# A change to a kernel

A Trainium2 kernel in raw Bass. Each change is traced through the code before it is run; then its result is given, and at the end why.

## The inputs

From the reference program:

~~~python
kernel_name = 'mk_macaron_d1_jaxref_r8_90a7e0'
_drawn_inputs = setup_inputs
def setup_inputs(seed: int=0):
    np.random.seed(seed)
    _w = jnp.asarray
    def _L0_attn_setup():
        import jax, jax.numpy as jnp
        import numpy as np
        N_HEAD = 16
        EPS = 1e-05
        ROPE_BASE = 10000.0
        key = jax.random.key(seed)
        ks = jax.random.split(key, 6)
        B, T, C = (2, 256, 128)
        s = 0.02
        return {'x': jax.random.normal(ks[0], (B, T, C), dtype=jnp.float32), 'wq': jax.random.normal(ks[1], (C, C), dtype=jnp.float32) * s, 'wk': jax.random.normal(ks[2], (C, C), dtype=jnp.float32) * s, 'wv': jax.random.normal(ks[3], (C, C), dtype=jnp.float32) * s, 'wproj': jax.random.normal(ks[4], (C, C), dtype=jnp.float32) * s, 'g_rms': jnp.ones((C // N_HEAD,), dtype=jnp.float32)}
    _L0_attn_in = _L0_attn_setup()
    def _L0_ffn_setup():
        import jax, jax.numpy as jnp
        import numpy as np
        D_MODEL, D_FF, N_EXP = (128, 512, 8)
        key = jax.random.key(seed)
        ks = jax.random.split(key, 8)
        s = lambda fan_in: 1.0 / np.sqrt(fan_in)
        x = jax.random.normal(ks[0], (4, 256, D_MODEL), dtype=jnp.float32)
        Wr = jax.random.uniform(ks[1], (N_EXP, D_MODEL), jnp.float32, -s(D_MODEL), s(D_MODEL))
        br = jax.random.uniform(ks[2], (N_EXP,), jnp.float32, -s(D_MODEL), s(D_MODEL))
        W1 = jax.random.uniform(ks[3], (N_EXP, D_FF, D_MODEL), jnp.float32, -s(D_MODEL), s(D_MODEL))
        b1 = jax.random.uniform(ks[4], (N_EXP, D_FF), jnp.float32, -s(D_MODEL), s(D_MODEL))
        W2 = jax.random.uniform(ks[5], (N_EXP, D_MODEL, D_FF), jnp.float32, -s(D_FF), s(D_FF))
        b2 = jax.random.uniform(ks[6], (N_EXP, D_MODEL), jnp.float32, -s(D_FF), s(D_FF))
        return {'x': x, 'Wr': Wr, 'br': br, 'W1': W1, 'b1': b1, 'W2': W2, 'b2': b2}
    _L0_ffn_in = _L0_ffn_setup()
    _d = {'L0_attn_x': _L0_attn_in['x'], 'L0_attn_wq': _L0_attn_in['wq'], 'L0_attn_wk': _L0_attn_in['wk'], 'L0_attn_wv': _L0_attn_in['wv'], 'L0_attn_wproj': _L0_attn_in['wproj'], 'L0_attn_g_rms': _L0_attn_in['g_rms'], 'L0_ffn_Wr': _L0_ffn_in['Wr'], 'L0_ffn_br': _L0_ffn_in['br'], 'L0_ffn_W1': _L0_ffn_in['W1'], 'L0_ffn_b1': _L0_ffn_in['b1'], 'L0_ffn_W2': _L0_ffn_in['W2'], 'L0_ffn_b2': _L0_ffn_in['b2']}
    _x0 = _d['L0_attn_x']
    _d['L0_attn_x'] = jax.random.normal(jax.random.fold_in(jax.random.key(seed), 1), (16, 256, 128), dtype=_x0.dtype)
    del _x0
    return _d
def setup_inputs(seed=0):
    import zlib
    import numpy as np
    out = dict(_drawn_inputs(seed))
    spreads = {'L0_attn_g_rms': (1.0, 0.6)}
    factors = {'L0_attn_wq': 6.196, 'L0_attn_wk': 8.0, 'L0_attn_wv': 5.443, 'L0_attn_wproj': 5.307}
    for name, (base, spread) in spreads.items():
        noise = np.random.default_rng([zlib.crc32(name.encode()), seed]).standard_normal(out[name].shape)
        drawn = base * np.exp(spread * noise) if base else spread * noise
        out[name] = jnp.asarray(drawn.astype(out[name].dtype))
    for name, factor in factors.items():
        out[name] = (out[name] * factor).astype(out[name].dtype)
    return out
~~~

## The kernel

This version passes the check below. Parts that the changes do not touch are left out, as marked.

~~~python
import concourse.bass as bass
from concourse import mybir
from contextlib import ExitStack
import numpy as np
P = 128
SEQ_TILES = 2
N_SEQ = 16
N_TILES = N_SEQ * SEQ_TILES
T = SEQ_TILES * P
N_HEAD = 16
HD = P // N_HEAD
N_EXP = 8
D_FF = 512
FC = D_FF // P
EPS = 1e-5
S_TILES = N_TILES + N_EXP - 1
CH = 4
N_CHUNK = N_TILES // CH
GH = 4
N_GRP = N_HEAD // GH
R_XS = 7
R_WS = 3
R_YS = 4
LEAD = 5
SPLIT = 3 * HD
R_QK = 8
R_V = 5
MAX_LEAD = 6
QKT_LEAD = 7
FIRST = -20
N_LOT = 1 + N_CHUNK
ROW = P + 3
CAP = N_TILES * P + P
R_X2 = 15
ROUTE_LOTS = ((0, 16), (16, 26), (26, 32))
POOL_NORM_AT = 42
POOL_LOGITS_AT = 45
NORM_AT = {57: 1}
INVERSE_AT = {44: 0, 57: 1}
LOGITS_AT = {58: 1}
HOT_AT = {46: 0, 58: 1}
PICK_AT = {47: 0, 59: 1}
SEEN_AT = {48: 0, 59: 1}
RANK_AT = {49: 0, 60: 1}
PLACE_AT = {50: 0, 60: 1}
TABLE_AT = 61
FULL = ROUTE_LOTS[1][1] - N_EXP + 1
TAIL = 65
DRAIN_FIRST = {1: (65,)}
DRAIN_SECOND = {2: (66, 67), 3: (68,)}
LAST = {"norm": 4, "inverse": 5, "logits": 5, "hot": 6, "seen": 7, "rank": 9, "place": 8, "ends": 9, "table": 10}
XN4_LATE = -2
HIGH_AT = {-12: 0, -5: 1}
GATHER_STEP = [-14, -14, -10, -10, -9, -5, -3, -1, -6, -3, -2, 1, 2, 5, 6, 9, 10, 13, 14, 17, 18, 21, 22, 25]
def program(nc, x, wqkvT, wpT, g_rms, wrT, br, w1T, b1, w2T, b2,
            ident, before, ones, expert_rank, tile_start, rope_cos, rope_sin, out):
    F32, F32R, I32, BF16 = mybir.dt.float32, mybir.dt.float32r, mybir.dt.int32, mybir.dt.bfloat16
    ALU, ACT, AX = mybir.AluOpType, mybir.ActivationFunctionType, mybir.AxisListType.X
    ds = bass.ds
    rows = nc.dram_tensor("rows", [N_TILES * P, P + 2], F32).ap()
    slots = nc.dram_tensor("slots", [N_EXP * CAP + P, ROW], F32).ap()
    mid = nc.dram_tensor("mid", [S_TILES * P, P], F32).ap()
    x_tiles = x.rearrange("(j p) d -> p j d", p=P)
    row_tiles = rows.rearrange("(j p) d -> p j d", p=P)
    ctx = ExitStack()
    with ctx:
        def sb(name, shape, dt=F32):
            return ctx.enter_context(nc.sbuf_tensor(name, shape, dt))
        def pb(name, shape=(P, 512), dt=F32):
            return ctx.enter_context(nc.psum_tensor(name, list(shape), dt))
        def sem(name):
            return ctx.enter_context(nc.semaphore(name))
        XX = sb("XX", [P, N_TILES, ROW])
        X, Rstd, NegMr, Id = XX[:, :, 0:P], XX[:, :, P], XX[:, :, P + 1], XX[:, :, P + 2].bitcast(I32)
        XN = sb("XN", [P, 2 * SEQ_TILES, P])
        Sent = sb("Sent", [P, ROW])
        W2 = sb("W2", [P, N_EXP * D_FF])
        B2 = sb("B2", [P, N_EXP * P])
        B1rows = sb("B1rows", [N_EXP * FC, P])
        B1T = sb("B1T", [P, N_EXP * FC])
        Wqkv = sb("Wqkv", [P, 3 * P + N_EXP])
        WrC = Wqkv[:, 2 * P:2 * P + N_EXP]
        Wp = sb("Wp", [P, P + N_EXP])
        WpT = sb("WpT", [P, P])
        Unit = sb("Unit", [P, P])
        Wr = sb("Wr", [P, N_EXP])
        Br = sb("Br", [P, N_EXP])
        I = sb("I", [P, P])
        Before = sb("Before", [P, P])
        Ones = sb("Ones", [P, P])
        Rank = sb("Rank", [P, N_EXP])
        Start = sb("Start", [P, S_TILES])
        Region = sb("Region", [P, N_EXP])
        G8 = sb("G8", [P, HD])
        Cos = sb("Cos", [P, SEQ_TILES, HD])
        Sin = sb("Sin", [P, SEQ_TILES, HD])
        RopeA = sb("RopeA", [P, SEQ_TILES, 2, HD])
        RopeB = sb("RopeB", [P, SEQ_TILES, 2, HD])
        St = sb("St", [P, N_TILES, 6])
        Mean = sb("Mean", [P, N_TILES])
        Dm = sb("Dm", [P, N_TILES])
        Var = sb("Var", [P, N_TILES])
        LnVar = sb("LnVar", [P, N_TILES])
        Std = sb("Std", [P, N_TILES])
        XnT = sb("XnT", [P, 2, T])
        Lg = sb("Lg", [P, N_TILES, N_EXP])
        Hot = sb("Hot", [P, N_TILES, N_EXP])
        Seen = sb("Seen", [P, N_TILES, N_EXP])
        Mx = sb("Mx", [P, N_TILES])
        OneCol = sb("OneCol", [P, N_TILES])
        Base = sb("Base", [P, N_EXP])
        Pad = sb("Pad", [P, N_EXP])
        PadI = sb("PadI", [P, N_EXP], I32)
        End = sb("End", [P, N_EXP])
        SlotF = sb("SlotF", [P, N_TILES])
        SlotI = sb("SlotI", [P, N_TILES], I32)
        ExpC = sb("ExpC", [P, S_TILES, N_EXP])
        ExpF = sb("ExpF", [P, S_TILES])
        ExpI = sb("ExpI", [P, S_TILES], I32)
        Exp2I = sb("Exp2I", [P, S_TILES], I32)
        OffF = sb("OffF", [P, S_TILES])
        OffI = sb("OffI", [P, S_TILES], I32)
        Counts = sb("Counts", [P, N_EXP])
        SentI = sb("SentI", [P, N_EXP], I32)
        Gap = sb("Gap", [P, N_EXP])
        Done = sb("Done", [P, N_EXP + 1])
        Run = sb("Run", [P, len(ROUTE_LOTS), N_EXP])
        Place = sb("Place", [P, N_TILES, N_EXP])
        Mod = sb("Mod", [P, N_TILES], I32)
        Div = sb("Div", [P, N_TILES], I32)
        ModF = sb("ModF", [P, N_TILES])
        DivF = sb("DivF", [P, N_TILES])
        Col = sb("Col", [P, P], BF16)
        TileCol = sb("TileCol", [P, S_TILES], BF16)
        FromEnd = sb("FromEnd", [P, N_TILES], BF16)
        Row = sb("Row", [P, 1])
        AtCol = sb("AtCol", [P, N_TILES, P], BF16)
        AtTile = sb("AtTile", [P, N_TILES, S_TILES], BF16)
        Ids = sb("Ids", [P, N_TILES, 2, S_TILES], BF16)
        TokLo = sb("TokLo", [P, S_TILES])
        TokF = sb("TokF", [P, S_TILES])
        TokI = sb("TokI", [P, S_TILES], I32)
        Xs = sb("Xs", [P, R_XS, ROW])
        Xs2 = AtCol[:].rearrange("p j d -> p (j d)").bitcast(F32)[:, 0:R_X2 * ROW].rearrange("p (u r) -> p u r", r=ROW)
        Xr = sb("Xr", [P, 2, P])
        Pt = sb("Pt", [P, 2, GH, SEQ_TILES, T])
        XsT = sb("XsT", [P, 2, P])
        Ws = sb("Ws", [P, R_WS, D_FF])
        W1 = sb("W1", [P, N_EXP * D_FF])
        Bs = sb("Bs", [P, 2, FC])
        HsT = sb("HsT", [P, 2, FC, P])
        Ys = sb("Ys", [P, R_YS, P])
        QkRaw = sb("QkRaw", [P, 2, SEQ_TILES, 2 * P + N_EXP])
        Vg = sb("Vg", [P, R_V, SEQ_TILES, N_GRP, GH * 32 + HD + 1])
        Sq = sb("Sq", [P, 2, 2, SEQ_TILES, P])
        XT = Sq[:].rearrange("p u q t d -> p u (q t d)")
        Ss = sb("Ss", [P, 2, SEQ_TILES * 2 * N_HEAD])
        Rr = sb("Rr", [P, 2, SEQ_TILES * 2 * N_HEAD])
        Rot = sb("Rot", [P, 2, 2, SEQ_TILES, P])
        RotB = sb("RotB", [P, 2, SEQ_TILES, P])
        Rn = sb("Rn", [P, 2, SEQ_TILES * 2 * N_HEAD, HD])
        Zero = sb("Zero", [P, HD])
        HL = sb("HL", [P, 2, 2, SEQ_TILES, N_HEAD, 4, HD], F32R)
        QkT = sb("QkT", [P, R_QK, 2, T], F32R)
        Smax = sb("Smax", [P, 2, SEQ_TILES, P])
        NmaxT = sb("NmaxT", [P, 2, T], F32R)
        YuT = sb("YuT", [P, N_GRP, T])
        Rden = sb("Rden", [P, SEQ_TILES * N_HEAD // 2, 2])
        Yn = sb("Yn", [P, SEQ_TILES, P])
        YnT = sb("YnT", [P, T])
        PS = pb("PS", [P, 8, 512])
        x_in = [sem(f"x_in{c}") for c in range(N_CHUNK)]
        turn_in = sem("turn_in")
        route_in = sem("route_in")
        b1_in = sem("b1_in")
        w_in = sem("w_in")
        wp_in = sem("wp_in")
        step_done = sem("step_done")
        stats_done = sem("stats_done")
        tables_ready = sem("tables_ready")
        ln_var = sem("ln_var")
        ln_log = sem("ln_log")
        ln_rstd = sem("ln_rstd")
        ln_shift = sem("ln_shift")
        wr_sum = sem("wr_sum")
        unit_ready = sem("unit_ready")
        wr_centred = sem("wr_centred")
        wpT_ps = sem("wpT_ps")
        wpT_ready = sem("wpT_ready")
        wpr_ps = sem("wpr_ps")
        wpr_ready = sem("wpr_ready")
        std_ready = sem("std_ready")
        logit_in = sem("logit_in")
        xr_ready = sem("xr_ready")
        x2_in = [sem(f"x2_in{u}") for u in range(R_X2)]
        sent_out = sem("sent_out")
        sent_ready = sem("sent_ready")
        lot_out = [sem(f"lot_out{i}") for i in range(len(ROUTE_LOTS))]
        lot_ready = sem("lot_ready")
        lg_terms = sem("lg_terms")
        lg_ready = sem("lg_ready")
        offs_ready = sem("offs_ready")
        xnT_ps = sem("xnT_ps")
        xnT_ready = sem("xnT_ready")
        logits_ps = sem("logits_ps")
        totals_ready = sem("totals_ready")
        counts_ps = sem("counts_ps")
        slots_ready = sem("slots_ready")
        at_col = sem("at_col")
        at_tile = sem("at_tile")
        ids_ready = sem("ids_ready")
        tok_ps = sem("tok_ps")
        tok_ready = sem("tok_ready")
        rows_out = [sem(f"rows_out{c}") for c in range(N_CHUNK)]
        b1_ps = sem("b1_ps")
        b1_ready = sem("b1_ready")
        b2_ready = sem("b2_ready")
        xs_in = [sem(f"xs_in{u}") for u in range(R_XS)]
        ws_ready = sem("ws_ready")
        xsT_ps = sem("xsT_ps")
        xsT_ready = sem("xsT_ready")
        bs_ready = sem("bs_ready")
        xb_ready = sem("xb_ready")
        h_ps = sem("h_ps")
        hA_ready = sem("hA_ready")
        hB_ready = sem("hB_ready")
        y_ps = sem("y_ps")
        y_ready = sem("y_ready")
        y_kept = [sem(f"y_kept{u}") for u in range(R_YS)]
        y_out = [sem(f"y_out{u}") for u in range(R_YS)]
        mid_in = [sem(f"mid_in{i}") for i in range(N_LOT + 1)]
        lot_stats = sem("lot_stats")
        lot_terms = sem("lot_terms")
        xn_seq = sem("xn_seq")
        filled6 = sem("filled6")
        emptied6 = sem("emptied6")
        filled7 = sem("filled7")
        emptied7 = sem("emptied7")
        ss_sum = sem("ss_sum")
        ss_ready = sem("ss_ready")
        ln_ready = sem("ln_ready")
        rr_ready = sem("rr_ready")
        rot_terms = sem("rot_terms")
        rot_ready = sem("rot_ready")
        rn_ready = sem("rn_ready")
# ... lines 246 to 255 left out
        N_ALL = N_SEQ * N_GRP
        N_CONST = 15
        END = N_ALL + 5
        LOT = [None, slice(0, 2), slice(2, CH)] + [slice(CH * c, CH * c + CH) for c in range(1, N_CHUNK)]
        LN = [slice(0, N_TILES)] + LOT[1:] + [slice(a, b) for a, b in ROUTE_LOTS]
        STATS_AT = {(-15, -4, 1)[c - 1] if c < 4 else 8 * c - 26: c + 2 for c in range(1, N_CHUNK)}
        ROOT_AT = {(-14, -3, 2)[c - 1] if c < 4 else 8 * c - 23: c + 2 for c in range(1, N_CHUNK)}
        POOL_LOTS = 6
        EARLY = 8
        GATHER_AT = {}
        for j in range(EARLY, N_TILES):
            GATHER_AT.setdefault(GATHER_STEP[j - EARLY], []).append(j)
        FILL = {-18: 40, -16: 1, -14: 4, -13: 0, -12: 3, -10: 4, -9: 3, -8: 3, -7: 4, -6: 3, -5: 2, -4: 2, -3: 1, -2: 2, -1: 1}
        def lot(j):
            return 1 if j < 2 else 2 + j // CH if j >= CH else 2
        HIGH, LOW = ((0, slice(0, 3, 2)), (1, slice(0, 2))), ((0, 1), (1, 2))
        def group(m):
            return 0 <= m < N_ALL
        def seq(n, lead):
            b, r = divmod(n + lead, N_GRP)
            return b if r == 0 and 0 <= b < N_SEQ else -1
        def score_bank(m, pair):
            return 4 if pair else 0 if m % 2 and group(m + MAX_LEAD) else 2
        def max_bank(m, pair):
            return 2 * ((m + pair) % 2)
        use6, use7 = {}, {}
        for n in range(FIRST, END):
# ... lines 283 to 292 left out
            if group(n + QKT_LEAD):
                use7["qkT", n + QKT_LEAD] = len(use7) + 1
            if n in RANK_AT:
                use7["rank", RANK_AT[n]] = len(use7) + 1
        use7["rank", len(ROUTE_LOTS) - 1] = len(use7) + 1
        def xt_bank(n):
            return n % 2 if n < S_TILES else 0
        def y_bank(n):
            return 6 + n % 2 if n < S_TILES else 1
        def tile_expert(k, t):
            return (Exp2I if k and t >= FULL else ExpI)[0:1, t:t + 1]
        def count(first, n, u):
            return len([t for t in range(first, n + 1) if t % R_YS == u])
# ... lines 306 to 339 left out
            def fetch_tile(t):
                n = S_TILES + t
                if t >= R_X2:
                    sp.wait_ge(y_out[(n - R_X2) % R_YS], 16 * count(S_TILES, n - R_X2, (n - R_X2) % R_YS))
                first = sp.value_load(OffI[0:1, t:t + 1], min_val=0, max_val=N_EXP * CAP)
                sp.dma_start(Xs2[:, t % R_X2, :], slots[ds(first, P), :]).then_inc(x2_in[t % R_X2], 16)
# ... lines 346 to 362 left out
        def _(pool):
# ... lines 364 to 395 left out
            def place(i, j):
                if j == ROUTE_LOTS[i][0]:
                    pool.wait_ge(lot_ready, i + 1)
                pool.indirect_dma_start(
                    slots, bass.IndirectOffsetOnAxis(ap=SlotI[:, j:j + 1], axis=0),
                    XX[:, j, :], None,
                    bounds_check=N_EXP * CAP - 1, oob_is_err=False).then_inc(lot_out[i], 16)
            def scatter(t):
                n = S_TILES + t
                pool.wait_ge(y_ready, n + 1)
                pool.indirect_dma_start(
                    out, bass.IndirectOffsetOnAxis(ap=Xs2[:, t % R_X2, P + 2:P + 3].bitcast(I32), axis=0),
                    Ys[:, n % R_YS, :], None,
                    bounds_check=N_TILES * P - 1, oob_is_err=False).then_inc(y_out[n % R_YS], 16)
            def fetch(j):
                pool.indirect_dma_start(
                    X[:, j, :], None, mid,
                    bass.IndirectOffsetOnAxis(ap=SlotI[:, j:j + 1], axis=0),
                    bounds_check=S_TILES * P - 1, oob_is_err=False).then_inc(mid_in[lot(j)], 16)
# ... lines 415 to 494 left out
            for n in range(FIRST, END):
                if STATS_AT.get(n - 1, 0) >= POOL_LOTS:
                    lot_layernorm(STATS_AT[n - 1])
                if seq(n, 16) >= 0:
# ... lines 499 to 501 left out
                if seq(n, 14) >= 0:
                    rope(seq(n, 14), 1)
                for j in GATHER_AT.get(n, ()):
                    fetch(j)
                if n == POOL_NORM_AT:
                    lot_layernorm(N_LOT + 1)
                if n == POOL_LOGITS_AT:
                    lot_logits()
            for i in range(2):
# ... lines 511 to 518 left out
        def _(pe):
            def turn_chunk(c, bank):
                for u in range(CH):
                    last = nc.tensor.transpose(PS[:, bank, u * P:(u + 1) * P], X[:, CH * c + u, :], I[:])
                last.then_inc(xnT_ps, 1)
            def logits(c, bank):
                pe.wait_ge(xnT_ready, c + 1)
                for u in range(CH):
                    j = CH * c + u
                    last = nc.tensor.matmul(PS[:, bank, j * N_EXP:(j + 1) * N_EXP],
                                            XT[:, c % 2, u * P:(u + 1) * P], WrC,
                                            start=True, stop=True)
                last.then_inc(logits_ps, 1)
            def totals():
                pe.wait_ge(totals_ready, 1)
                tot = Seen[:, N_TILES - 1, :]
                nc.tensor.matmul(PS[:, 3, 0:N_EXP], Before[:], tot, start=True, stop=True)
                nc.tensor.matmul(PS[:, 3, N_EXP:2 * N_EXP], Ones[:], tot, start=True, stop=True).then_inc(counts_ps, 1)
# ... lines 537 to 553 left out
            def experts(k):
                K0 = k * S_TILES
                def x_transpose(t):
                    n = K0 + t
                    pe.wait_ge(xr_ready, n + 1)
                    if n >= (1 if k else 2):
                        pe.wait_ge(xsT_ready, n if k else n - 1)
                    nc.tensor.transpose(PS[:, xt_bank(n), 0:P], Xr[:, n % 2, :], I[:]).then_inc(xsT_ps, 1)
# ... lines 562 to 586 left out
                for t in range(S_TILES + 1):
                    if k:
                        for n in DRAIN_FIRST.get(t, ()):
                            step(n)
                        if t == LAST["rank"]:
# ... lines 592 to 596 left out
                    if k:
                        for n in DRAIN_SECOND.get(t, ()):
                            step(n)
                    if t + 1 < S_TILES:
# ... lines 601 to 603 left out
            def fill_const(count):
                for _ in range(count):
                    nc.tensor.matmul(PS[:, 7, :], Col[:], Col[:].unsqueeze(1).to_broadcast([P, 4, P]), start=True, stop=True)
# ... lines 607 to 630 left out
            def project_qkv(b, tt):
                if tt == 0:
                    pe.wait_ge(emptied7, use7["turn", N_GRP * b - 17])
                if use6[f"qkv{tt}", b] > 1:
                    pe.wait_ge(emptied6, use6[f"qkv{tt}", b] - 1)
                nc.tensor.matmul(PS[:, 6, 0:3 * P + N_EXP], XnT[:, b % 2, tt * P:(tt + 1) * P], Wqkv[:],
                                 start=True, stop=True).then_inc(filled6, 1)
# ... lines 638 to 667 left out
            def max_transpose(b):
                pe.wait_ge(smax_ready, 2 * N_GRP * (b + 1))
                if not group(N_GRP * b - 2 + MAX_LEAD):
                    pe.wait_ge(emptied7, use7["nmaxT", b] - 1)
                for tt in range(SEQ_TILES):
                    last = nc.tensor.transpose(PS[:, 7, tt * P:(tt + 1) * P], Smax[:, b % 2, tt, :], I[:])
                last.then_inc(filled7, 1)
# ... lines 675 to 701 left out
            def y_transpose(b):
                pe.wait_ge(emptied6, use6["yu", 2 * b + 1])
                for tt in range(SEQ_TILES):
                    for p in range(2):
                        at = (2 * tt + p) * P
                        last = nc.tensor.transpose(PS[:, 7, at:at + P], YuT[:, (2 * b + p) % N_GRP, tt * P:(tt + 1) * P], I[:])
                last.then_inc(filled7, 1)
# ... lines 709 to 719 left out
            def project(b):
                pe.wait_ge(emptied7, use7["turn", N_GRP * b + 7])
                if b == 0:
                    pe.wait_ge(wpr_ready, 1)
                for tt in range(SEQ_TILES):
                    last = nc.tensor.matmul(PS[:, 7, tt * (P + N_EXP):(tt + 1) * (P + N_EXP)], YnT[:, tt * P:(tt + 1) * P], Wp[:],
                                            start=True, stop=True)
                last.then_inc(filled7, 1)
            def fill(n):
                for _ in range(FILL.get(n, 0)):
                    nc.tensor.matmul(PS[:, 5, :], AtCol[:, 0, :], AtCol[:, 0:4, :].rearrange("p j d -> p (j d)"),
                                     start=True, stop=True)
# ... lines 732 to 736 left out
            def step(n):
                fill(n)
                if group(n):
                    scores(n)
                if group(n + MAX_LEAD):
                    max_scores(n + MAX_LEAD, 0)
                if n - 1 in RANK_AT or not group(n + MAX_LEAD):
                    for key in (("yb", seq(n, -5)), ("nmaxT", seq(n, 2)), ("proj", seq(n, -8)), ("turn", n), ("qkT", n + QKT_LEAD)):
                        if key in use7:
                            pe.wait_ge(emptied7, use7[key] - 1)
                            break
                if seq(n, -5) >= 0:
                    y_transpose(seq(n, -5))
                if seq(n, 2) >= 0:
                    max_transpose(seq(n, 2))
                if seq(n, -8) >= 0:
                    project(seq(n, -8))
                if ("turn", n) in use7:
                    turn(n)
                if group(n - 1):
                    values(n - 1)
                if group(n + QKT_LEAD) and not group(n - 1):
                    qk_transpose(n + QKT_LEAD)
                if group(n + MAX_LEAD):
                    max_scores(n + MAX_LEAD, 1)
                if group(n + QKT_LEAD) and group(n - 1):
                    qk_transpose(n + QKT_LEAD)
                if seq(n, 16) >= 0:
                    project_qkv(seq(n, 16), 0)
                if seq(n, 14) >= 0:
                    project_qkv(seq(n, 14), 1)
                if n in RANK_AT:
                    rank(RANK_AT[n])
            for n in range(FIRST, TAIL):
                step(n)
            experts(1)
        @block.scalar
        def _(act):
            def copy(dst, src):
                return nc.scalar.activation(dst, src, ACT.Copy)
# ... lines 777 to 784 left out
            def chunk_copy(c, bank):
                act.wait_ge(xnT_ps, c + 1)
                if c >= 2:
                    act.wait_ge(logits_ps, c - 1)
                copy(XT[:, c % 2, :], PS[:, bank, :]).then_inc(xnT_ready, 1)
            def ids():
                act.wait_ge(at_tile, 1)
                act.wait_ge(const_done, N_CONST)
                nc.scalar.activation(Ids[:, :, 1, :], AtTile[:], ACT.Copy, scale=Row[:, 0:1]).then_inc(ids_ready, 1)
            def experts(k):
                K0 = k * S_TILES
                def x_evacuate(t):
                    n = K0 + t
                    act.wait_ge(xsT_ps, n + 1)
                    if n >= 2:
                        act.wait_ge(h_ps, n - 1)
                    copy(XsT[:, n % 2, :], PS[:, xt_bank(n), 0:P]).then_inc(xsT_ready, 1)
# ... lines 802 to 811 left out
                def w_copy(t):
                    n = K0 + t
                    e = act.value_load(tile_expert(k, t), min_val=0, max_val=N_EXP - 1)
                    if n >= R_WS:
                        act.wait_ge(h_ps, n - R_WS + 1)
                    copy(Ws[:, n % R_WS, :], W1[:, ds(e * D_FF, D_FF)]).then_inc(ws_ready, 1)
                def begin():
                    act.wait_ge(slots_ready, k + 1)
                    act.wait_ge(w_in, 16 * 8)
                    for t in range(R_WS):
                        w_copy(t)
                def run():
                    x_evacuate(0)
                    for t in range(S_TILES):
                        if k:
                            for n in DRAIN_FIRST.get(t, ()):
                                step(n)
                            if t == LAST["inverse"]:
# ... lines 830 to 837 left out
                        if k:
                            for n in DRAIN_SECOND.get(t, ()):
                                step(n)
                return begin, run
# ... lines 842 to 856 left out
            def exps(m, pair):
                if pair == 0:
                    act.wait_ge(score_ps, m + 1)
                nc.scalar.activation(Pt[:, m % 2, 2 * pair:2 * pair + 2, :, :].rearrange("p h c t -> p (h c t)"),
                                     PS[:, score_bank(m, pair):score_bank(m, pair) + 2, :].rearrange("p h t -> p (h t)"),
                                     ACT.Exp, bias=1.0).then_inc(exp_ready, 1)
            def yu_copy(j):
                b = j // 2
                act.wait_ge(filled6, use6["yu", j])
                if b >= 2:
                    act.wait_ge(filled7, use7["yb", b - 2])
                copy(YuT[:, j % N_GRP, :], PS[:, 6, 0:T]).then_inc(emptied6, 1)
            def max_copy(b):
                act.wait_ge(filled7, use7["nmaxT", b])
                if b >= 2:
                    act.wait_ge(score_ps, N_GRP * (b - 1))
                nc.scalar.activation(NmaxT[:, b % 2, :], PS[:, 7, 0:T], ACT.Copy, bias=-1.0, scale=-1.0).then_inc(emptied7, 1)
# ... lines 874 to 896 left out
            def qkT_copy(m):
                act.wait_ge(filled7, use7["qkT", m])
                if m >= R_QK:
                    act.wait_ge(score_ps, m - R_QK + 1)
                copy(QkT[:, m % R_QK].rearrange("p q t -> p (q t)"), PS[:, 7, :]).then_inc(emptied7, 1)
# ... lines 902 to 909 left out
            def high(b):
                u, n = b % 2, SEQ_TILES * N_HEAD
                act.wait_ge(rn_ready, b + 1)
                for qk, slots in HIGH:
                    hl = HL[:, u, qk].rearrange("p t h s d -> p (t h) s d")
                    last = copy(hl[:, :, slots, :], Rn[:, u, n * qk:n * qk + n].unsqueeze(2).to_broadcast([P, n, 2, HD]))
                last.then_inc(hi_ready, 1)
            begin, run = experts(1)
            def step(n):
                if group(n):
                    exps(n, 0)
                if seq(n, 2) >= 0:
                    max_copy(seq(n, 2))
                if ("turn", n) in use7:
                    turn_copy(n)
                if group(n):
                    exps(n, 1)
                if group(n - 1) and n % 2 == 0:
                    yu_copy(n // 2 - 1)
                if group(n + QKT_LEAD):
                    qkT_copy(n + QKT_LEAD)
                if n in ROOT_AT:
                    inverse_deviation(ROOT_AT[n])
                if seq(n, 12) >= 0:
                    inverse_root(seq(n, 12))
                if seq(n, 16) >= 0:
                    qkv_copy(seq(n, 16), 0)
                if seq(n, 14) >= 0:
                    qkv_copy(seq(n, 14), 1)
                if n in HIGH_AT:
                    high(HIGH_AT[n])
                if n in INVERSE_AT:
                    inverse_deviation(N_LOT + 1 + INVERSE_AT[n])
            for n in range(FIRST, TAIL):
                step(n)
# ... lines 945 to 948 left out
        def _(dve):
            def link(ins):
                links[0] += 1
                ins.then_inc(step_done, 1)
                dve.wait_ge(step_done, links[0])
            links = [0]
            tt_, ts_ = nc.vector.tensor_tensor, nc.vector.tensor_scalar
            def stats(r, done):
                for j in range(r.start, r.stop):
                    last = nc.vector.bn_stats(St[:, j, :], X[:, j, :])
                last.then_inc(done, 1)
            def layernorm(i):
                r = LN[i]
                if 1 <= i <= N_LOT:
                    dve.wait_ge(lot_stats, i)
                else:
                    dve.wait_ge(stats_done, N_CHUNK + (r.stop // SEQ_TILES if i else 0))
                tt_(Mean[:, r], St[:, r, 1], St[:, r, 4], ALU.add)
                tt_(Dm[:, r], St[:, r, 1], St[:, r, 4], ALU.subtract)
                link(tt_(Var[:, r], St[:, r, 2], St[:, r, 5], ALU.add))
                ts_(Mean[:, r], Mean[:, r], 0.5, None, ALU.mult)
                link(tt_(Dm[:, r], Dm[:, r], Dm[:, r], ALU.mult))
                link(nc.vector.scalar_tensor_tensor(out=Var[:, r], in0=Dm[:, r], scalar=P / 4.0, in1=Var[:, r],
                                                    op0=ALU.mult, op1=ALU.add))
                ts_(Var[:, r], Var[:, r], 1.0 / P, EPS, ALU.mult, ALU.add).then_inc(ln_var, 1)
            def row_shift(i):
                r = slice(*ROUTE_LOTS[i - 1]) if i else slice(0, N_TILES)
                dve.wait_ge(ln_rstd, N_LOT + 1 + i if i else 1)
                nc.vector.scalar_tensor_tensor(out=NegMr[:, r], in0=Mean[:, r], scalar=-1.0, in1=Rstd[:, r],
                                               op0=ALU.mult, op1=ALU.mult).then_inc(ln_shift, 1)
            def scaled_logits(r, logits):
                shape = [P, r.stop - r.start, N_EXP]
                link(tt_(Lg[:, r], logits, Rstd[:, r].unsqueeze(2).to_broadcast(shape), ALU.mult))
                link(tt_(Lg[:, r], Lg[:, r], Br[:].unsqueeze(1).to_broadcast(shape), ALU.add))
            def one_hot(r):
                shape = [P, r.stop - r.start, N_EXP]
                over_experts = lambda a: a.unsqueeze(2).to_broadcast(shape)
                ranks = Rank[:].unsqueeze(1).to_broadcast(shape)
                link(nc.vector.tensor_reduce(Mx[:, r], Lg[:, r], AX, ALU.max))
                link(tt_(Hot[:, r], Lg[:, r], over_experts(Mx[:, r]), ALU.is_ge))
                link(tt_(Lg[:, r], Hot[:, r], ranks, ALU.mult))
            def pick(r):
                shape = [P, r.stop - r.start, N_EXP]
                over_experts = lambda a: a.unsqueeze(2).to_broadcast(shape)
                ranks = Rank[:].unsqueeze(1).to_broadcast(shape)
                link(nc.vector.tensor_reduce(Mx[:, r], Lg[:, r], AX, ALU.max))
                link(tt_(Hot[:, r], ranks, over_experts(Mx[:, r]), ALU.is_equal))
            def seen(r):
                for e in range(N_EXP):
                    last = nc.vector.tensor_tensor_scan(Seen[:, r, e], OneCol[:, r], Hot[:, r, e], 0.0, ALU.mult, ALU.add)
                return last
            def slot_numbers(r):
                shape = [P, r.stop - r.start, N_EXP]
                link(tt_(Place[:, r], Seen[:, r], Base[:].unsqueeze(1).to_broadcast(shape), ALU.add))
                link(tt_(Place[:, r], Place[:, r], Hot[:, r], ALU.mult))
                link(nc.vector.tensor_reduce(SlotF[:, r], Place[:, r], AX, ALU.add))
                return nc.vector.tensor_copy(SlotI[:, r], SlotF[:, r])
            def whole_tiles(counts, up):
                shift = P.bit_length() - 1
                link(ts_(PadI[:], counts, float(P - 1 if up else 0), None, ALU.add))
                link(ts_(PadI[:], PadI[:], shift, shift, ALU.logical_shift_right, ALU.logical_shift_left))
                link(nc.vector.tensor_copy(Pad[:], PadI[:]))
            def ends():
                link(nc.vector.tensor_tensor_scan(End[:], OneCol[:, 0:N_EXP], Pad[:], 0.0, ALU.mult, ALU.add))
            def tile_experts(a, b, into):
                shape = [P, b - a, N_EXP]
                link(tt_(ExpC[:, a:b], End[:].unsqueeze(1).to_broadcast(shape),
                         Start[:, 0:b - a].unsqueeze(2).to_broadcast(shape), ALU.is_le))
                link(nc.vector.tensor_reduce(ExpF[:, a:b], ExpC[:, a:b], AX, ALU.add))
                return ts_(into[:, a:b], ExpF[:, a:b], float(N_EXP - 1), None, ALU.min)
            def tile_offsets(a, b):
                shape = [P, b - a, N_EXP]
                link(tt_(ExpC[:, a:b], ExpC[:, a:b], Gap[:].unsqueeze(1).to_broadcast(shape), ALU.mult))
                link(nc.vector.tensor_reduce(OffF[:, a:b], ExpC[:, a:b], AX, ALU.add))
                link(tt_(OffF[:, a:b], OffF[:, a:b], Start[:, 0:b - a], ALU.add))
            def lot_logits(i):
                r = slice(*ROUTE_LOTS[i])
                row_shift(i + 1)
                dve.wait_ge(emptied7, use7["proj", r.stop // SEQ_TILES - 1])
                scaled_logits(r, Lg[:, r])
            def lot_seen(i):
# ... lines 1030 to 1035 left out
                run.then_inc(totals_ready, 1)
            def lot_take(i):
                dve.wait_ge(filled7, use7["rank", i])
                if i == len(ROUTE_LOTS) - 1:
                    tt_(SentI[:], PS[:, 7, N_EXP:2 * N_EXP], Region[:], ALU.add).then_inc(sent_ready, 1)
                if i:
                    link(nc.vector.tensor_copy(Counts[:], PS[:, 7, N_EXP:2 * N_EXP]))
                nc.vector.scalar_tensor_tensor(out=Base[:], in0=PS[:, 7, 0:N_EXP], scalar=-1.0, in1=Region[:],
                                               op0=ALU.add, op1=ALU.add).then_inc(emptied7, 1)
            def lot_place(i):
                dve.wait_ge(emptied7, use7["rank", i])
                slot_numbers(slice(*ROUTE_LOTS[i])).then_inc(lot_ready, 1)
# ... lines 1048 to 1058 left out
            def rest_ends():
                whole_tiles(Counts[:], True)
                link(tt_(Pad[:], Pad[:], Done[:, 0:N_EXP], ALU.subtract))
                ends()
                link(tt_(Gap[:], Done[:, 1:N_EXP + 1], Done[:, 0:N_EXP], ALU.subtract))
                link(tt_(Gap[:], Gap[:], Pad[:], ALU.subtract))
                link(ts_(Gap[:], Gap[:], float(CAP), None, ALU.add))
            def rest_table():
                tile_experts(FULL, S_TILES, Exp2I).then_inc(slots_ready, 1)
                dve.wait_ge(slots_ready, 3)
                tile_offsets(FULL, S_TILES)
                ts_(OffI[:, FULL:S_TILES], OffF[:, FULL:S_TILES], Done[:, 0:1], float(N_EXP * CAP), ALU.add, ALU.min)\
                    .then_inc(offs_ready, 1)
            def route():
                every = slice(0, N_TILES)
                dve.wait_ge(logits_ps, N_CHUNK)
                dve.wait_ge(route_in, 16 * 5)
                scaled_logits(every, PS[:, 2, 0:N_TILES * N_EXP].rearrange("p (j e) -> p j e", e=N_EXP))
                one_hot(every)
                pick(every)
                seen(every).then_inc(totals_ready, 1)
                dve.wait_ge(counts_ps, 1)
                whole_tiles(PS[:, 3, N_EXP:2 * N_EXP], True)
                ends()
                link(nc.vector.scalar_tensor_tensor(out=Base[:], in0=End[:], scalar=-1.0, in1=Pad[:],
                                                    op0=ALU.add, op1=ALU.subtract))
                link(tt_(Base[:], Base[:], PS[:, 3, 0:N_EXP], ALU.add))
                link(slot_numbers(every))
                ts_(Mod[:], SlotI[:], P - 1, None, ALU.bitwise_and)
                link(ts_(Div[:], SlotI[:], P.bit_length() - 1, None, ALU.logical_shift_right))
                nc.vector.tensor_copy(ModF[:], Mod[:])
                dve.wait_ge(const_done, N_CONST)
                link(nc.vector.tensor_copy(DivF[:], Div[:]))
                wide = [P, N_TILES, S_TILES]
                tt_(AtTile[:], TileCol[:].unsqueeze(1).to_broadcast(wide),
                    DivF[:].unsqueeze(2).to_broadcast(wide), ALU.is_equal).then_inc(at_tile, 1)
                dve.wait_ge(at_tile, 1)
                tt_(Ids[:, :, 0, :], AtTile[:], FromEnd[:].unsqueeze(2).to_broadcast(wide), ALU.mult).then_inc(ids_ready, 1)
                for a in range(0, N_TILES, N_TILES // 2):
                    b = a + N_TILES // 2
                    wide = [P, N_TILES // 2, P]
                    tt_(AtCol[:, a:b, :], Col[:].unsqueeze(1).to_broadcast(wide),
                        ModF[:, a:b].unsqueeze(2).to_broadcast(wide), ALU.is_equal).then_inc(at_col, 1)
                tile_experts(0, S_TILES, ExpI).then_inc(slots_ready, 1)
                dve.wait_ge(w_in, 16 * 8)
                ts_(B2[:], B2[:], 0.5, None, ALU.mult).then_inc(b2_ready, 1)
                dve.wait_ge(b2_ready, 1)
                dve.wait_ge(b1_ready, 1)
                dve.wait_ge(tok_ps, 1)
                link(nc.vector.tensor_copy(TokLo[:], PS[:, 3, S_TILES:2 * S_TILES]))
                link(nc.vector.scalar_tensor_tensor(out=TokF[:], in0=PS[:, 3, 0:S_TILES], scalar=-float(P), in1=TokLo[:],
                                                    op0=ALU.mult, op1=ALU.add))
                ts_(TokI[:], TokF[:], float(N_TILES * P), None, ALU.add).then_inc(tok_ready, 1)
            def experts(k):
                K0 = k * S_TILES
                def scale(t):
                    n = K0 + t
                    u, ring, sems, xs = (t % R_X2, R_X2, x2_in, Xs2) if k else (t % R_XS, R_XS, xs_in, Xs)
                    dve.wait_ge(sems[u], 16 * (t // ring + 1))
                    if n >= 2:
                        dve.wait_ge(xsT_ps, n - 1)
                    ts_(Xr[:, n % 2, :], xs[:, u, 0:P], xs[:, u, P:P + 1], xs[:, u, P + 1:P + 2],
                        ALU.mult, ALU.add).then_inc(xr_ready, 1)
                def load(t):
                    n = K0 + t
                    e = dve.value_load(tile_expert(k, t), min_val=0, max_val=N_EXP - 1)
                    if n >= 2:
                        dve.wait_ge(hA_ready, n - 1)
                        dve.wait_ge(hB_ready, n - 1)
                    nc.vector.tensor_copy(Bs[:, n % 2, :], B1T[:, ds(e * FC, FC)]).then_inc(bs_ready, 1)
                    xs = Xs2[:, t % R_X2, 0:P] if k else Xs[:, t % R_XS, 0:P]
                    tt_(xs, xs, B2[:, ds(e * P, P)], ALU.add).then_inc(xb_ready, 1)
                def relu(t):
                    n = K0 + t
                    dve.wait_ge(h_ps, n + 1)
                    dve.wait_ge(bs_ready, n + 1)
                    if n >= 2:
                        dve.wait_ge(y_ps, n - 1)
                    for c in range(2, FC):
                        last = ts_(HsT[:, n % 2, c, :], PS[:, 3 + 2 * (n % 2), (c - 2) * P:(c - 1) * P],
                                   Bs[:, n % 2, c:c + 1], 0.0, ALU.add, ALU.max)
                    last.then_inc(hB_ready, 1)
                def output(t):
                    n = K0 + t
                    dve.wait_ge(y_ps, n + 1)
                    dve.wait_ge(xb_ready, n + 1)
                    if n >= R_YS:
                        if n - R_YS < S_TILES:
                            dve.wait_ge(y_kept[n % R_YS], 16 * count(0, n - R_YS, n % R_YS))
                        else:
                            dve.wait_ge(y_out[n % R_YS], 16 * count(S_TILES, n - R_YS, n % R_YS))
                    xs = Xs2[:, t % R_X2, 0:P] if k else Xs[:, t % R_XS, 0:P]
                    nc.vector.scalar_tensor_tensor(out=Ys[:, n % R_YS, :], in0=PS[:, y_bank(n), 0:P], scalar=0.5, in1=xs,
                                                   op0=ALU.mult, op1=ALU.add).then_inc(y_ready, 1)
                scale(0)
                scale(1)
                load(0)
                for t in range(S_TILES + 1):
                    if t < S_TILES:
                        relu(t)
                    if t + 2 < S_TILES:
                        scale(t + 2)
                    if t + 1 < S_TILES:
                        if k and t + 1 == FULL:
                            dve.wait_ge(slots_ready, 3)
                        load(t + 1)
                    if t >= 1:
                        output(t - 1)
                    if k:
                        for n in DRAIN_FIRST.get(t, ()) + DRAIN_SECOND.get(t, ()):
                            step(n)
                        last_lot(t)
            def reload(i):
                dve.wait_ge(mid_in[i], 16 * (LOT[i].stop - LOT[i].start))
                stats(LOT[i], lot_stats)
            nc.vector.memset(Unit[:], 1.0).then_inc(unit_ready, 1)
            link(nc.vector.memset(OneCol[:], 1.0))
            dve.wait_ge(turn_in, 16 * 2)
            dve.wait_ge(wr_sum, 1)
            nc.vector.scalar_tensor_tensor(out=WrC, in0=PS[:, 5, 0:N_EXP], scalar=-1.0 / P, in1=Wr[:],
                                           op0=ALU.mult, op1=ALU.add).then_inc(wr_centred, 1)
            for c in range(N_CHUNK):
                dve.wait_ge(x_in[c], 16)
                stats(slice(CH * c, CH * c + CH), stats_done)
            layernorm(0)
            row_shift(0)
            route()
            experts(0)
            half = HD // 2
            for qk in range(2):
                scale = HD ** -0.5 if qk == 0 else 1.0
                for a, c in ((0, half), (half, 0)):
                    wide = [P, SEQ_TILES, half]
                    g_same = G8[:, a:a + half].unsqueeze(1).to_broadcast(wide)
                    g_swap = G8[:, c:c + half].unsqueeze(1).to_broadcast(wide)
                    nc.vector.scalar_tensor_tensor(out=RopeA[:, :, qk, a:a + half], in0=Cos[:, :, a:a + half],
                                                   scalar=scale, in1=g_same, op0=ALU.mult, op1=ALU.mult)
                    last = nc.vector.scalar_tensor_tensor(out=RopeB[:, :, qk, a:a + half], in0=Sin[:, :, a:a + half],
                                                          scalar=scale, in1=g_swap, op0=ALU.mult, op1=ALU.mult)
            last.then_inc(tables_ready, 1)
            dve.wait_ge(tables_ready, 1)
            dve.wait_ge(wpr_ps, 1)
            nc.vector.tensor_copy(Wp[:, P:P + N_EXP], PS[:, 1, P:P + N_EXP]).then_inc(wpr_ready, 1)
            reload(1)
            layernorm(1)
            def xn(b):
                dve.wait_ge(ln_rstd, lot(SEQ_TILES * b) + 1)
                if b >= 2:
                    dve.wait_ge(filled7, use7["turn", N_GRP * (b - 2) - 17])
                for j in range(SEQ_TILES * b, SEQ_TILES * (b + 1)):
                    last = ts_(XN[:, j % (2 * SEQ_TILES), :], X[:, j, :], Mean[:, j:j + 1], Rstd[:, j:j + 1],
                               ALU.subtract, ALU.mult)
                last.then_inc(xn_seq, 1)
            def sums(b):
                u = b % 2
                dve.wait_ge(emptied6, use6["qkv1", b])
                if b >= 2:
                    dve.wait_ge(rr_ready, b - 1)
                nc.vector.tensor_reduce(Ss[:, u], Sq[:, u].rearrange("p q t (h d) -> p (q t h) d", d=HD),
                                        AX, ALU.add).then_inc(ss_sum, 1)
                dve.wait_ge(ss_sum, b + 1)
                ts_(Ss[:, u], Ss[:, u], 1.0 / HD, EPS, ALU.mult, ALU.add).then_inc(ss_ready, 1)
            def normalise(b):
                u = b % 2
                dve.wait_ge(rr_ready, b + 1)
                dve.wait_ge(rot_ready, SEQ_TILES * (b + 1))
                if b >= 2:
                    dve.wait_ge(hl_ready, b - 1)
                n = SEQ_TILES * 2 * N_HEAD
                tt_(Rn[:, u], Rot[:, u].rearrange("p q t (h d) -> p (q t h) d", d=HD),
                    Rr[:, u].unsqueeze(2).to_broadcast([P, n, HD]), ALU.mult).then_inc(rn_ready, 1)
            def low(b):
                u, n = b % 2, SEQ_TILES * N_HEAD
                dve.wait_ge(hi_ready, b + 1)
                for qk, lo in LOW:
                    hl = HL[:, u, qk].rearrange("p t h s d -> p (t h) s d")
                    last = tt_(hl[:, :, lo, :], Rn[:, u, n * qk:n * qk + n], hl[:, :, 0, :].bitcast(F32), ALU.subtract)
                last.then_inc(hl_ready, 1)
            def maxima(m, pair):
                b, g = divmod(m, N_GRP)
                dve.wait_ge(smax_ps, 2 * m + pair + 1)
                if b >= 2:
                    dve.wait_ge(filled7, use7["nmaxT", b - 2])
                at = 64 * pair + g
                nc.vector.tensor_reduce(Smax[:, b % 2, :, at:at + 33:32].rearrange("p t h -> p h t"),
                                        PS[:, max_bank(m, pair):max_bank(m, pair) + 2, :].rearrange("p h (t s) -> p h t s", s=T),
                                        AX, ALU.max).then_inc(smax_ready, 1)
            def y_normalise(b):
                dve.wait_ge(filled7, use7["yb", b])
                yb = PS[:, 7, :].rearrange("p (n r) -> p n r", r=32)[:, :, 0:2 * (HD + 1)].rearrange("p n (j r) -> p n j r", j=2)
                nc.vector.reciprocal(Rden[:], yb[:, :, :, HD]).then_inc(rden_ready, 1)
                dve.wait_ge(rden_ready, b + 1)
                if b >= 1:
                    dve.wait_ge(filled7, use7["turn", N_GRP * (b - 1) + 7])
                tt_(Yn[:].rearrange("p t (n j d) -> p (t n) j d", j=2, d=HD), yb[:, :, :, 0:HD],
                    Rden[:].unsqueeze(3).to_broadcast([P, SEQ_TILES * N_HEAD // 2, 2, HD]), ALU.mult)\
                    .then_inc(emptied7, 1)
            def residual(b):
                dve.wait_ge(filled7, use7["proj", b])
                xs = X[:, SEQ_TILES * b:SEQ_TILES * (b + 1), :]
                ps = PS[:, 7, 0:SEQ_TILES * (P + N_EXP)].rearrange("p (t d) -> p t d", d=P + N_EXP)
                lg = Lg[:, SEQ_TILES * b:SEQ_TILES * (b + 1), :]
                dve.wait_ge(logit_in, b + 1)
                tt_(xs, ps[:, :, 0:P], xs, ALU.add)
                tt_(lg, ps[:, :, P:P + N_EXP], lg, ALU.add).then_inc(emptied7, 1)
                dve.wait_ge(emptied7, use7["proj", b])
                stats(slice(SEQ_TILES * b, SEQ_TILES * b + SEQ_TILES), stats_done)
            def step(n):
                if RANK_AT.get(n - 1) == 0:
                    lot_take(0)
                if group(n + MAX_LEAD):
                    maxima(n + MAX_LEAD, 0)
                if seq(n, -5) >= 0:
                    y_normalise(seq(n, -5))
                if seq(n, -8) >= 0:
                    residual(seq(n, -8))
                if group(n + MAX_LEAD):
                    maxima(n + MAX_LEAD, 1)
                if seq(n, 20) >= 0 and n != XN4_LATE - 2:
                    xn(seq(n, 20))
                if n == XN4_LATE:
                    xn(4)
                if n == FIRST:
                    reload(2)
                    layernorm(2)
                if n in STATS_AT:
                    reload(STATS_AT[n])
                    if STATS_AT[n] < POOL_LOTS:
                        layernorm(STATS_AT[n])
                if seq(n, 13) >= 0:
                    sums(seq(n, 13))
                if seq(n, 11) >= 0 and n != -7:
                    normalise(seq(n, 11))
                if n == -11:
                    low(0)
                if n == -6:
                    normalise(1)
                if n in PLACE_AT:
                    if PLACE_AT[n]:
                        lot_take(PLACE_AT[n])
                    lot_place(PLACE_AT[n])
                if n in NORM_AT:
                    layernorm(N_LOT + 1 + NORM_AT[n])
                if n in LOGITS_AT:
                    lot_logits(LOGITS_AT[n])
                if n in HOT_AT:
                    if HOT_AT[n] == 0:
                        dve.wait_ge(lg_ready, 1)
                    one_hot(slice(*ROUTE_LOTS[HOT_AT[n]]))
                if n in PICK_AT:
                    pick(slice(*ROUTE_LOTS[PICK_AT[n]]))
                if n in SEEN_AT:
                    lot_seen(SEEN_AT[n])
                if n == TABLE_AT:
                    full_table()
            def last_lot(t):
                i = len(ROUTE_LOTS) - 1
                if t == LAST["norm"]:
                    layernorm(N_LOT + 1 + i)
                if t == LAST["logits"]:
                    lot_logits(i)
                if t == LAST["hot"]:
                    one_hot(slice(*ROUTE_LOTS[i]))
                    pick(slice(*ROUTE_LOTS[i]))
                if t == LAST["seen"]:
                    lot_seen(i)
                if t == LAST["place"]:
                    lot_take(i)
                    lot_place(i)
                if t == LAST["ends"]:
                    rest_ends()
                if t == LAST["table"]:
                    rest_table()
            for n in range(FIRST, TAIL):
                step(n)
            link(nc.vector.memset(Done[:, N_EXP:N_EXP + 1], 0.0))
            experts(1)
def kernel(**inputs):
    import concourse.bacc as bacc
    from concourse.bass_utils import run_bass_kernel_spmd
    def lay(a):
        return np.ascontiguousarray(a)
    a = {n.replace("L0_attn_", "").replace("L0_ffn_", ""): np.asarray(v) for n, v in inputs.items()}
    inv_freq = (1.0 / np.float32(10000.0) ** (np.arange(0, HD, 2, dtype=np.float32) / np.float32(HD))).astype(np.float32)
    freqs = np.outer(np.arange(T, dtype=np.float32), inv_freq).astype(np.float32)
    def bf16(v):
        import ml_dtypes
        return v.astype(ml_dtypes.bfloat16).astype(np.float32).reshape(SEQ_TILES, P, HD // 2).transpose(1, 0, 2)
    cos, sin = bf16(np.cos(freqs)), bf16(np.sin(freqs))
    row = np.arange(P)
    arrays = {
        "x": lay(a["x"].reshape(N_TILES * P, P)),
        "wqkvT": lay(np.concatenate([a["wq"].T, a["wk"].T, a["wv"].T], 1)),
        "wpT": lay(a["wproj"].T),
        "g_rms": lay(a["g_rms"]),
        "wrT": lay(a["Wr"].T),
        "br": lay(a["br"]),
        "w1T": lay(a["W1"].transpose(2, 0, 1).reshape(P, N_EXP * D_FF)),
        "b1": lay(a["b1"].reshape(N_EXP * D_FF)),
        "w2T": lay(a["W2"].reshape(N_EXP, P, FC, P).transpose(3, 0, 2, 1).reshape(P, N_EXP * D_FF)),
        "b2": lay(a["b2"].reshape(N_EXP * P)),
        "ident": np.eye(P, dtype=np.float32),
        "before": (row[:, None] < row[None, :]).astype(np.float32),
        "ones": np.ones((P, P), np.float32),
        "expert_rank": np.tile(N_EXP - np.arange(N_EXP, dtype=np.float32), (P, 1)),
        "tile_start": (P * np.arange(S_TILES, dtype=np.float32))[None, :],
        "rope_cos": lay(np.concatenate([cos, cos], -1)),
        "rope_sin": lay(np.concatenate([sin, -sin], -1)),
    }
    nc = bacc.Bacc("TRN2", target_bir_lowering=False, num_devices=1)
    args = [nc.dram_tensor(n, v.shape, mybir.dt.from_np(v.dtype), kind="ExternalInput").ap() for n, v in arrays.items()]
    out = nc.dram_tensor("out", (N_TILES * P, P), mybir.dt.float32, kind="ExternalOutput").ap()
    program(nc, *args, out)
    r = run_bass_kernel_spmd(nc, [arrays], core_ids=[0])
    return r.results[0]["out"].reshape(N_SEQ, T, P)
~~~

## The check

Each version is built for the chip and then run in the instruction-level simulator with its race detector on. The run must end, and the outputs must be finite and agree with the reference within bounds. A version can fail by a data race, a semaphore race, a deadlock, NaN or inf, wrong values, a read of memory that it has not written, or a refusal by the build. The simulator fills memory that was never written with NaN and refuses most reads of bytes that still belong to an earlier tile.

## Change 1, to the kernel above

~~~diff
--- before.py
+++ after.py
@@ -33,16 +33,16 @@
 CAP = N_TILES * P + P
 R_X2 = 15
 ROUTE_LOTS = ((0, 16), (16, 26), (26, 32))
-POOL_NORM_AT = 42
-POOL_LOGITS_AT = 45
-NORM_AT = {57: 1}
-INVERSE_AT = {44: 0, 57: 1}
-LOGITS_AT = {58: 1}
-HOT_AT = {46: 0, 58: 1}
-PICK_AT = {47: 0, 59: 1}
-SEEN_AT = {48: 0, 59: 1}
-RANK_AT = {49: 0, 60: 1}
-PLACE_AT = {50: 0, 60: 1}
+POOL_NORM_AT = 44
+POOL_LOGITS_AT = 47
+NORM_AT = {56: 1}
+INVERSE_AT = {46: 0, 57: 1}
+LOGITS_AT = {57: 1}
+HOT_AT = {50: 0, 58: 1}
+PICK_AT = {50: 0, 58: 1}
+SEEN_AT = {51: 0, 59: 1}
+RANK_AT = {51: 0, 59: 1}
+PLACE_AT = {52: 0, 60: 1}
 TABLE_AT = 61
 FULL = ROUTE_LOTS[1][1] - N_EXP + 1
 TAIL = 65
~~~

### Trace

1. The diff, hunk by hunk (one hunk, ten constants):
- `POOL_NORM_AT` 42→44 and `POOL_LOGITS_AT` 45→47: Pool work for route lot 0 (tiles 0-15), touching `ln_var` and `lg_ready`.
- `NORM_AT` 57→56 for lot 1 (tiles 16-25): DVE `layernorm(11)`, `St`, `Mean`, `Var`, `ln_var`.
- `INVERSE_AT` 44→46 for lot 0, lot 1 unchanged at 57: ACT, `ln_rstd`.
- `LOGITS_AT` 58→57 for lot 1: DVE `lot_logits(1)`, `Lg`.
- `HOT_AT`, `PICK_AT`: lot 0 from 46/47 to 50/50, lot 1 from 58/59 to 58/58: `Hot`, `Mx`, `Lg`.
- `SEEN_AT`: 48→51, lot 1 stays 59: `totals_ready`.
- `RANK_AT`: 49→51 and 60→59: PE, PSUM bank 7, `filled7`, `emptied7`, and the numbering in `use7`.
- `PLACE_AT`: 50→52, lot 1 stays 60: `lot_take`, `lot_place`, `SlotI`, `lot_ready`.
No shape or allocation changes.

2. Pool constants. Lot 0 ends at sequence 7. `residual(b)` runs where `seq(n, -8) >= 0`, so n = 4b+8 and b=7 is at n=36. Pool's norm at 44 is later than that. The bodies of Pool's `lot_layernorm` and `lot_logits` are left out, so their waits are not guessed at. Pool's gathers end at the last step in `GATHER_STEP`, 25, well before 44.

3. `NORM_AT` 56. Is the data of sequence 12 present? `residual(12)` runs at n = 4·12+8 = 56, and in DVE `step` the residual call stands above `if n in NORM_AT`. `layernorm(11)` takes the else branch: `stats_done >= N_CHUNK + 26//2` = 8+13 = 21. The eight initial chunks give 8, and residuals 0 to 12 give 13, totalling 21. The wait is met by work already issued on DVE, and it orders the read of `St`.

4. Could DVE's `ln_var` increment for lot 1 be mistaken for Pool's for lot 0? At n=50 `if HOT_AT[n] == 0: dve.wait_ge(lg_ready, 1)` makes DVE wait for Pool's logits of lot 0 before it reaches step 56. Pool's `lot_layernorm(10)` is issued earlier in Pool's stream than `lot_logits`. The inner waits are left out, but the printed order gives no competing increment.

5. `LOGITS_AT` 57. `lot_logits(1)` calls `row_shift(2)`, which waits `ln_rstd >= N_LOT+1+2` = 12. ACT issues `inverse_deviation(11)` at the end of its step 57. Does ACT need something DVE does only after that point? The printed ACT step 57 waits on `score_ps` and `filled7`, which PE supplies; group(64) is false, so there is no `qkT_copy`. PE step 57 takes bank 7 for `yb` 13, and DVE consumes that in `y_normalise(13)`, above the logits. There is no cycle here. The second wait, `emptied7 >= use7["proj", 12]`, is met by `residual(12)` at step 56.

6. `HOT_AT`, `PICK_AT` and `SEEN_AT`. In one step the code calls `one_hot`, then `pick`, and one step later `lot_seen`; `one_hot` and `pick` link each instruction with a completion wait on `step_done`. Joining hot and pick at 50 and 58 keeps `Mx`, `Hot` and `Lg` ordered. The inside of `lot_seen` is partly left out; it ends with `run.then_inc(totals_ready, 1)`.

7. `RANK_AT` 51 for lot 0. Bank 7 has `turn` at n=4b+7=51 (b=11), then `qkT` 58, then the rank. At PE step 52, `n - 1 in RANK_AT` holds. The keys are tried: `yb` seq(52,-5) is -1, `nmaxT` seq(52,2) is -1, `proj` seq(52,-8)=11 is present. PE waits `emptied7 >= use7["proj", 11] - 1`, so the rank must have been emptied. Who empties it? DVE: `if RANK_AT.get(n - 1) == 0: lot_take(0)`, the first statement of DVE step 52, above `residual(11)`. It needs only `filled7` of the rank from PE step 51. The order closes.

8. `RANK_AT` 59 for lot 1. PE step 59 has `turn` (4·13+7=59); group(66) is false, so there is no `qkT`; then `rank(1)`. DVE step 59 calls `lot_seen(1)`, so totals are supplied without needing PE step 60. Let the rank's number in `use7` be K; the numbering loop puts `use7["rank", 1]` at the end of step 59, so the next step's first use gets K+1.

9. PE step 60. `n - 1 = 59` is in `RANK_AT`, and group(66) is also false. Keys: `yb` seq(60,-5): 55 is not a multiple of 4; `nmaxT` seq(60,2): 62 is not; `proj` seq(60,-8) = 52/4 = 13 is present. PE executes `pe.wait_ge(emptied7, use7["proj", 13] - 1)`, a wait for K, before `project(13)` is issued.

10. Who raises `emptied7` to K? Is the take again at the head of the DVE step? The head test is `RANK_AT.get(n - 1) == 0`; at n=60 the value is 1, so it is false. Lot 1's take is in `if n in PLACE_AT: if PLACE_AT[n]: lot_take(PLACE_AT[n])`, with `PLACE_AT[60] = 1`. That stands below `if seq(n, -8) >= 0: residual(seq(n, -8))`.
DVE step 60 therefore first runs `residual(13)`, whose opening line is `dve.wait_ge(filled7, use7["proj", 13])`, a wait for K+1. Only `project(13)` brings that increment, and PE holds it behind `emptied7 >= K`. DVE reaches the `lot_take(1)` that increments `emptied7` to K only after `residual(13)`.

11. Could another increment let one side go? Bank 7's earlier uses account for `emptied7` up to K-1. PE issues no further `filled7` until it passes its wait, so ACT gets no later bank-7 copy. `filled7` stays at K. DVE's stream is in order and cannot reach the take early; the Trainium skill's PSUM page says VectorE queues are strict FIFO.
In the old numbers the rank sat at the end of step 60, after `project(13)`, and step 61's `y_transpose(14)` waited on a take that DVE did in step 60. Moving the rank one step ahead of the projection, with the take left in step 60, turns this into a cycle.

12. `PLACE_AT` 52 for lot 0: `lot_place(0)` waits `emptied7 >= use7["rank", 0]`, met by the take at the head of the same step. `TABLE_AT` is unmoved and is never reached.

13. Weighing: lot 0's moves close on printed lines where these are shown. For lot 1, PE waits on DVE's take while DVE waits on PE's projection of sequence 13, on every schedule. Nothing met earlier in the printed lines fails. The forecast is a hang at step 60.

Verdict before the run: it deadlocks (chance of passing: 3 in 100).

### Result

The version deadlocked.

~~~text
DeadlockException: Deadlock detected!
simulate(): machine quiescent with 5 timeline(s) still parked — deadlock:
  Core 0: ACT waits for PE, PE waits for ACT.
  Core 0: ACT is stuck at I-10752 (EventSemaphore, just before kernel.py:776): filled6 (Sem214) is 61 and must be >= 62. PE I-6749 (Matmult, kernel.py:698) would add 1, but comes 10 instructions after I-6739, where PE is stuck; 2 more instructions would add to it.
  Core 0: PE is stuck at I-6739 (EventSemaphore, just before kernel.py:725): emptied7 (Sem217) is 128 and must be >= 129. ACT I-10819 (Activation, kernel.py:776) would add 1, but comes 25 instructions after I-10752, where ACT is stuck; 8 more instructions would add to it.
  Core 0: SP is stuck at I-263 (EventSemaphore, just before kernel.py:344): offs_ready (Sem153) is 0 and must be >= 1. DVE I-14274 (TensorCopy, kernel.py:1055) would add 1, but comes 25 instructions after I-14229, where DVE is stuck; 1 more instruction would add to it.
  Core 0: PL is stuck at I-1749 (RegisterMove, just before kernel.py:399): lot_ready (Sem150) is 1 and must be >= 2. DVE I-14246 (TensorCopy, kernel.py:1005) would add 1, but comes 10 instructions after I-14229, where DVE is stuck; 1 more instruction would add to it.
  Core 0: DVE is stuck at I-14229 (EventSemaphore, just before kernel.py:1262): filled7 (Sem216) is 129 and must be >= 130. PE I-6741 (Matmult, kernel.py:725) would add 1, but comes 2 instructions after I-6739, where PE is stuck; 7 more instructions would add to it.
~~~

## Trying a fix

Step 10 names this fault. PE stands before `project(13)` at `emptied7` 128, needing 129; DVE stands in `residual(13)` at `filled7` 129, needing 130. ACT's wait for `filled6` 62 follows PE. Both lots' takes belong at the step head following their rank.

~~~diff
--- before.py
+++ after.py
@@ -1265,6 +1265,6 @@
                 stats(slice(SEQ_TILES * b, SEQ_TILES * b + SEQ_TILES), stats_done)
             def step(n):
-                if RANK_AT.get(n - 1) == 0:
-                    lot_take(0)
+                if n - 1 in RANK_AT:
+                    lot_take(RANK_AT[n - 1])
                 if group(n + MAX_LEAD):
                     maxima(n + MAX_LEAD, 0)
@@ -1295,6 +1295,4 @@
                     normalise(1)
                 if n in PLACE_AT:
-                    if PLACE_AT[n]:
-                        lot_take(PLACE_AT[n])
                     lot_place(PLACE_AT[n])
                 if n in NORM_AT:
~~~

At step 60 `lot_take(1)` needs only the rank from PE step 59 and raises `emptied7` to 129, so `project(13)` and then `residual(13)` can go. `lot_place(1)` still follows in that step, and lot 0's order is unchanged. `Base` was last read by lot 0's linked `slot_numbers`. Each rank is taken once. The drain after step 60 has not run with these constants, and its left-out lines are the remaining risk; the same take-then-residual order already passed step 52. Chance of passing: 88 in 100.

The patched version passed the check.

The run bears out the whole patch and lets the drain after step 60 finish; the patched version was not run on a chip. It cures the fault, for the order of the two waits itself changes. All of the change's constants stay. The take merely runs before `residual(13)` instead of after it. By the printed lines, returning only lot 1's `RANK_AT` to 60 would also break the cycle (not run), but it gives up that part of the change. Neither hunk was run alone.

## Why change 1 failed

The rule, from the code: the use of bank 7 that follows a rank may start only after `lot_take` has raised `emptied7` for it, so DVE must take before it waits for that next use. The passing kernel ranked lot 1 after `project(13)`, and lot 0's take already stood at the head. A chip would hang too (not run): the waits are in its program, and the PSUM page calls the VectorE queue strict FIFO.

The trace in hindsight. The trace's forecast was right. Steps 9 and 10 decided it.

Step 5 is false where it says "the printed ACT step 57 waits on `score_ps` and `filled7`". At n=57 there is no `max_copy` (59 is not a multiple of 4), no `turn` (the printed uses fall on `4b+7` and `4b-17`, which miss 57), no `qkT_copy`, and the odd n skips `yu_copy`; only the `score_ps` wait of `exps` is printed there, and the waits of `inverse_deviation` are left out. The slip does not touch the verdict.

Steps 2, 4 and 6 leaned on left-out bodies of `lot_layernorm`, `lot_logits` and `lot_seen`. The patched version keeps those new constants and passes, which settles those doubts for the simulator only.

To carry over. When a bank's use is moved, find its next user and check that the consumer's engine reaches the release before it waits for that next user's data.
